# A change to a kernel

A Trainium2 kernel in raw Bass. Each change is traced through the code before it is run; then its result is given, and at the end why.

## The inputs

From the reference program:

~~~python
kernel_name = 'mk_decoder_postln_d1_seqx_r4_8bd3c4'
~~~

The reference program's inputs, by name, type and shape:

~~~text
x: float32 [4, 512, 512]
fside_BxS2xS2_0: float32 [4, 512, 512]
ctx_1024: float32 [4, 512, 256]
L0_attn_q_a_w: float32 [384, 512]
L0_attn_q_a_ln_w: float32 [384]
L0_attn_q_b_w: float32 [3072, 384]
L0_attn_kv_a_w: float32 [192, 512]
L0_attn_kv_a_ln_w: float32 [128]
L0_attn_kv_b_w: float32 [4096, 128]
L0_attn_o_w: float32 [512, 2048]
L0_ffn_Wg: float32 [8, 512, 512]
L0_ffn_Wu: float32 [8, 512, 512]
L0_ffn_Wd: float32 [8, 512, 512]
L0_ffn_Wr: float32 [512, 8]
L0_ffn_temperature: float32 [1]
~~~

## The kernel

This version passes the check below. Parts that the changes do not touch are left out, as marked.

~~~python
from contextlib import ExitStack
import numpy as np
import concourse.bass as bass
from concourse import mybir
# ... lines 5 to 10 stand in the diff
P = 128
B, S, D = 4, 512, 512
H, NOPE, ROPE, VD = 16, 128, 64, 128
QL, KL = 384, 128
QB = S // P
NT = B * QB
KD = D // P
KQ = QL // P
NP = H // 2
E, FF = 8, 512
KF = FF // P
INNER = 256
RMS_EPS, LN_EPS, Q_EPS, QMAX = 1e-6, 1e-5, 1e-6, 127.0
SCALE = float(NOPE + ROPE) ** -0.5
MASKED = -1e30
ROUND = 1.5 * 2.0 ** 23
SWAP = [(i + 16) % 32 for i in range(32)]
SEEN = [(q + 1) * P for q in range(QB)]
def past(engine, semaphore, count):
    if not (isinstance(count, int) and count == 0):
        engine.wait_ge(semaphore, count)
class Chain:
    def __init__(self, engine, semaphore, base=0):
        self.engine, self.semaphore, self.base, self.n = engine, semaphore, base, 0
    def link(self, instruction):
        self.n += 1
        instruction.then_inc(self.semaphore, 1)
        self.engine.wait_ge(self.semaphore, self.base + self.n)
class Space:
    def __init__(self, nc, stack):
        self.nc, self.stack = nc, stack
    def sb(self, name, shape, dtype=F32):
        return self.stack.enter_context(self.nc.sbuf_tensor(name, shape, dtype))
    def psum(self, name, shape, dtype=F32):
        return self.stack.enter_context(self.nc.psum_tensor(name, shape, dtype))
    def sem(self, name):
        return self.stack.enter_context(self.nc.semaphore(name))
    def banks(self, name, n):
        return [self.psum(f"{name}{i}", [P, 512]) for i in range(n)]
def split_matmul(nc, out, w_hi, w_lo, x_hi, x_lo, start, stop):
    nc.tensor.matmul(out, w_hi, x_hi, start=start, stop=False)
    nc.tensor.matmul(out, w_hi, x_lo, start=False, stop=False)
    return nc.tensor.matmul(out, w_lo, x_hi, start=False, stop=stop)
def latent_phase(nc, g, io):
    with ExitStack() as stack:
# ... lines 56 to 72 left out
        nt = m.sb("newton", [P, QB, 2])
# ... lines 74 to 78 left out
        turned = m.banks("turned_bank", 3)
# ... lines 80 to 89 left out
        root_ready = m.sem("root_ready")
        normed = m.sem("normed")
# ... lines 92 to 100 left out
        dve_step = m.sem("lat_dve_step")
        block = stack.enter_context(nc.Block())
        @block.sync
        def _(sp):
            sp.dma_start(wa[:], io["w_a"].rearrange("(k p) n -> p k n", p=P)).then_inc(weights_in, 16)
            sp.dma_start(wr[:], io["w_kr"].rearrange("(k p) n -> p k n", p=P)).then_inc(weights_in, 16)
            xt_view = io["x_t"].rearrange("b (k p) n -> b p k n", p=P)
            sp.dma_start(x_t[:], xt_view[0]).then_inc(x_in, 16)
            for dst, name in ((g.ident, "ident"), (mask_in, "mask"), (g.cos, "cos"), (g.sin, "sin"), (g.ones, "ones")):
                sp.dma_start(dst[:], io[name]).then_inc(consts_in, 16)
            sp.dma_start(kv_gain[:], io["kv_ln"].partition_broadcast(P)).then_inc(consts_in, 16)
            sp.dma_start(g.q_gain[:], io["q_ln"]).then_inc(consts_in, 16)
            sp.dma_start(g.res[:], io["x"].rearrange("b (t p) n -> p (b t) n", p=P)).then_inc(consts_in, 16)
            with sp.Fori(1, B) as b:
                sp.wait_ge(x_split, b)
                sp.dma_start(x_t[:], xt_view[bass.ts(b, 1)].rearrange("b p k n -> (b p) k n")).then_inc(x_in, 16)
            sp.wait_ge(consts_in, 8 * 16)
        @block.scalar
        def _(act):
# ... lines 120 to 122 left out
            with act.Fori(0, B) as b:
# ... lines 124 to 133 left out
                for c in range(KQ + 1):
                    act.wait_ge(turn_mm, (KQ + 1) * b + c + 1)
                    bank = turned[c % 3]
                    dst = g.qn_hi[:, c, bass.ts(b, S)] if c < KQ else g.key_hi[:, bass.ts(b, S)]
# ... lines 138 to 141 left out
        def _(dve):
# ... lines 143 to 193 left out
        def _(pool):
            pool.wait_ge(consts_in, 8 * 16)
            with pool.Fori(0, B) as b:
                pool.wait_ge(rot_read, b + 1)
                nc.gpsimd.tensor_tensor(rot_swapped[:], rot_swapped[:], g.sin[:], ALU.mult).then_inc(pool_step, 1)
                pool.wait_ge(pool_step, b + 1)
                nc.gpsimd.tensor_tensor(rot[:], rot[:], rot_swapped[:], ALU.add).then_inc(rot_ready, 1)
# ... lines 201 to 224 left out
def attention_phase(nc, g, io):
    NS = 2 * B
    with ExitStack() as stack:
# ... lines 228 to 253 left out
        turned = m.banks("prob_bank", 2)
# ... lines 255 to 300 left out
        block = stack.enter_context(nc.Block())
# ... lines 302 to 480 left out
        def _(act):
# ... lines 482 to 492 left out
            def softmax(j, h, first_two):
                if not first_two:
                    act.wait_ge(turn_mm, 3 * (j - 1))
                for i, group in enumerate(GROUPS):
                    act.wait_ge(max_ready, NG * j + i + 1)
                    for q in group:
                        last = nc.scalar.activation(probs_at(h, q, 0, SEEN[q]), score_at(q), ACT.Exp,
                                                    bias=neg_max[:, h, q:q + 1], accum_out=row_sum[:, h, q:q + 1])
                    last.then_inc(exp_done, 1)
            def turn(j, parts):
# ... lines 503 to 537 left out
        def _(dve):
# ... lines 539 to 547 left out
            def front_one(kind, p, a, index):
                if kind == "wq":
                    dve.wait_ge(front_mm, index + 1)
                    src = front[:, 0:KQ * KL].rearrange("p (c n) -> p c n", c=KQ)
# ... lines 552 to 574 left out
            def normalise(j, h):
# ... lines 576 to 578 left out
                for q in range(QB):
                    row = probs_at(h, q, 0, SEEN[q])
                    last = nc.vector.tensor_scalar(row, row, row_inv[:, h, q:q + 1], None, ALU.mult)
                last.then_inc(probs_ready, 1)
            def turn(j, parts):
# ... lines 584 to 593 left out
            def add(n, b, tiles):
                for t in tiles:
                    bank = outp if t % 2 == 0 else mixed
                    row = g.res[:, b * QB + t, :]
# ... lines 598 to 643 left out
        def _(pool):
            def rope(n):
                pool.wait_ge(rope_read, n + 1)
                nc.gpsimd.tensor_tensor(rot_swapped[:], rot_swapped[:], g.sin[:], ALU.mult).then_inc(rope_swapped, 1)
                pool.wait_ge(rope_swapped, n + 1)
                nc.gpsimd.tensor_tensor(rot[:], rot[:], rot_swapped[:], ALU.add).then_inc(rope_turned, 1)
                pool.wait_ge(rope_hi, n + 1)
                nc.gpsimd.tensor_tensor(qr[64:P, 0, :], rot[0:64, :], qr[0:64, 0, :].bitcast(F32), ALU.subtract)
                nc.gpsimd.tensor_tensor(qr[0:64, 1, :], rot[64:P, :], qr[64:P, 1, :].bitcast(F32),
# ... lines 653 to 659 stand in the diff
    chain.link(last)
    nc.vector.memset(carry[:, 1:2], 0.0)
# ... lines 662 to 893 stand in the diff
        h_lo = m.sb("h_lo", [P, KF, S], F32R)
        silu = m.sb("silu", [P, S])
        h = m.sb("h", [P, S])
        wr = m.sb("router", [P, KD, E])
        wr_hi = m.sb("router_hi", [P, KD, E], F32R)
        wr_lo = m.sb("router_lo", [P, KD, E], F32R)
        temp = m.sb("temperature", [P, 1])
# ... lines 901 to 914 stand in the diff
        xturn_mm = m.sem("xturn_mm")
# ... lines 916 to 924 left out
        h_hi_ready = m.sem("h_hi_ready")
# ... lines 926 to 933 stand in the diff
        block = stack.enter_context(nc.Block())
        SPLITS = 2 * KF + 1
        def split_slices():
            for f in range(KF):
                for which in (0, 1):
                    yield which, slice(f * P, (f + 1) * P)
            yield 2, slice(0, D)
        @block.sync
        def _(sp):
# ... lines 943 to 950 stand in the diff
                    sp.dma_start(raw[i][:], views[i][bass.ts(e, 1)].rearrange("e p k n -> (e p) k n")).then_inc(w_in[i], 16)
                sp.wait_ge(w_ready, SPLITS * e)
                sp.dma_start(raw[2][:], views[2][bass.ts(e, 1)].rearrange("e p k n -> (e p) k n")).then_inc(w_in[2], 16)
            out = io["out"].rearrange("b (t p) n -> p (b t) n", p=P)
            for b in range(B):
                sp.wait_ge(normed, b + 1)
                sp.dma_start(out[:, b * QB:(b + 1) * QB, :], g.res[:, b * QB:(b + 1) * QB, :]).then_inc(out_done, 16)
            sp.wait_ge(out_done, 16 * B)
        @block.tensor
        def _(pe):
            for t in range(NT):
                bank = down[t % QB]
# ... lines 963 to 977 left out
            with pe.Fori(0, E) as e:
                for b in range(B):
                    turn = B * e + b
                    tokens = slice(b * S, (b + 1) * S)
                    for f in range(KF):
# ... lines 983 to 986 left out
                        for which, bank in ((0, gate[f % 2]), (1, up[f % 2])):
                            for k in range(KD):
                                cols = slice(f * P, (f + 1) * P)
# ... lines 990 to 1004 left out
        def _(act):
            for t in range(NT):
                act.wait_ge(xturn_mm, t + 1)
                nc.scalar.activation(x_hi[:, :, t * P:(t + 1) * P],
                                     down[t % QB][:].rearrange("p (k n) -> p k n", k=KD), ACT.Copy).then_inc(xturn_hi, 1)
            def split(e, after):
                for i, (which, cols) in enumerate(split_slices()):
                    if i < 2:
                        act.wait_ge(w_in[which], 16 * (e + 1))
                    elif which == 2:
                        act.wait_ge(w_in[2], 16 * (e + 1))
                    if after is not None:
                        if which == 2:
                            act.wait_ge(down_mm, B * QB * e)
                        elif which == 0:
                            act.wait_ge(gate_up_mm, B * KF * e - KF + i // 2 + 1)
                    nc.scalar.activation(w_hi[which][:, :, cols], raw[which][:, :, cols],
                                         ACT.Copy).then_inc(w_hi_ready, 1)
            def silus(e, b):
                for f in range(KF):
# ... lines 1025 to 1027 left out
                    nc.scalar.activation(silu[:], gate[f % 2][:], ACT.Silu).then_inc(silu_ready, 1)
                    act.wait_ge(h_ready, n + 3)
                    nc.scalar.activation(h_hi[:, f, :], h[:], ACT.Copy).then_inc(h_hi_ready, 1)
            split(0, None)
            act.wait_ge(logit_scaled, 1)
            nc.scalar.activation(r[1][:], r[0][:], ACT.Exp, scale=-1.0).then_inc(exp_ready, 1)
            act.wait_ge(near_ready, 1)
            nc.scalar.activation(r[1][:], r[0][:], ACT.Exp, scale=-1.0 / 0.1)
            nc.scalar.activation(r[2][:], r[0][:], ACT.Exp, scale=-1.0 / 0.3).then_inc(exp_ready, 1)
            with act.Fori(0, E - 1) as e:
                for b in range(B):
                    silus(e, b)
# ... lines 1040 to 1048 stand in the diff
            dve.wait_ge(router_in, 32)
            nc.vector.tensor_copy(wr_hi[:], wr[:]).then_inc(h_ready, 1)
            dve.wait_ge(h_ready, 1)
            nc.vector.tensor_tensor(wr_lo[:], wr[:], wr_hi[:].bitcast(F32), ALU.subtract).then_inc(h_ready, 1)
            chain.link(nc.vector.reciprocal(temp[:], temp[:]))
            for t in range(NT):
                dve.wait_ge(xturn_hi, t + 1)
# ... lines 1056 to 1067 stand in the diff
            dve.wait_ge(exp_ready, 1)
            chain.link(nc.vector.tensor_scalar(r[1][:], r[1][:], 1.0, None, ALU.add))
            chain.link(nc.vector.reciprocal(r[2][:], r[1][:]))
# ... lines 1071 to 1099 left out
            chain.link(nc.vector.tensor_tensor(fallback[:], fallback[:], none[:].unsqueeze(2).to_broadcast([P, NT, E]),
                                               ALU.mult))
            chain.link(nc.vector.tensor_scalar(none[:], none[:], -1.0, 1.0, ALU.mult, ALU.add))
            chain.link(nc.vector.tensor_tensor(weight[:], weight[:], none[:].unsqueeze(2).to_broadcast([P, NT, E]),
                                               ALU.mult))
# ... lines 1105 to 1111 stand in the diff
                        n = KF * turn + f
                        dve.wait_ge(silu_ready, n + 1)
                        nc.vector.tensor_tensor(h[:], up[f % 2][:], silu[:], ALU.mult).then_inc(h_ready, 1)
                        dve.wait_ge(h_hi_ready, n + 1)
                        nc.vector.tensor_tensor(h_lo[:, f, :], h[:], h_hi[:, f, :].bitcast(F32),
                                                ALU.subtract).then_inc(h_split, 1)
                        dve.wait_ge(h_split, n + 1)
                    for t in range(QB):
                        tile = b * QB + t
                        dve.wait_ge(down_mm, QB * turn + t + 1)
# ... lines 1122 to 1137 stand in the diff
        class g:
            res = m.sb("res", [P, NT, D])
            ident = m.sb("ident", [P, P])
# ... lines 1141 to 1147 stand in the diff
            g.sin = a.sb("sin", [P, S])
            g.q_gain = a.sb("q_gain", [P, KQ])
# ... lines 1150 to 1154 left out
            g.kr_lo = a.sb("kr_lo", [P, B * S], F32R)
            g.val_hi = a.sb("val_hi", [P, NT, KL], F32R)
# ... lines 1157 to 1162 stand in the diff
    half = ROPE // 2
    return np.concatenate([np.r_[q * 16:q * 16 + 16, half + q * 16:half + q * 16 + 16] for q in range(2)])
# ... lines 1165 to 1179 left out
def lay_out(inputs):
# ... lines 1181 to 1183 left out
    wq = a["L0_attn_q_b_w"].reshape(H, NOPE + ROPE, QL)
# ... lines 1185 to 1206 left out
def kernel(**inputs):
# ... lines 1208 to 1211 left out
    io = {k: nc.dram_tensor(f"in_{k}", v.shape, mybir.dt.from_np(v.dtype), kind="ExternalInput").ap()
          for k, v in arrays.items()}
    io["out"] = nc.dram_tensor("out_y", (B, S, D), F32, kind="ExternalOutput").ap()
# ... lines 1215 to 1217 left out
~~~

## The check

Each version is built for the chip and then run in the instruction-level simulator with its race detector on. The run must end, and the outputs must be finite and agree with the reference within bounds. A version can fail by a data race, a semaphore race, a deadlock, NaN or inf, wrong values, a read of memory that it has not written, or a refusal by the build. The simulator fills memory that was never written with NaN and refuses most reads of bytes that still belong to an earlier tile.

## Change 1, to the kernel above

~~~diff
--- before.py
+++ after.py
@@ -5,6 +5,7 @@
 F32 = mybir.dt.float32
 F32R = mybir.dt.float32r
 BF16 = mybir.dt.bfloat16
+I32 = mybir.dt.int32
 ALU = mybir.AluOpType
 ACT = mybir.ActivationFunctionType
 AX_X = mybir.AxisListType.X
@@ -653,7 +654,17 @@
                                         ALU.subtract).then_inc(rope_ready, 1)
             with pool.Fori(0, B * NP) as n:
                 rope(n)
-def norm_rows(nc, dve, chain, carry, rows, n, stats, mean_var, inv, newton, variance_ready, root_ready, count):
+def inverse_root(nc, chain, x, y, t):
+    xi, yi = x.bitcast(I32), y.bitcast(I32)
+    chain.link(nc.vector.tensor_scalar(yi, xi, 1, None, ALU.logical_shift_right))
+    chain.link(nc.vector.tensor_scalar(yi, yi, -1.0, float(0x5F3759DF), ALU.mult, ALU.add))
+    for _ in range(3):
+        chain.link(nc.vector.scalar_tensor_tensor(t, y, -0.5, y, ALU.mult, ALU.mult))
+        chain.link(nc.vector.tensor_tensor(t, t, x, ALU.mult))
+        chain.link(nc.vector.scalar_tensor_tensor(y, t, 1.5, y, ALU.add, ALU.mult))
+ROOT_LINKS = 11
+def norm_rows(nc, chain, space, rows, n):
+    stats, mean_var, inv, variance, t0, carry = space
     nc.vector.memset(carry[:, 0:1], 0.0)
     for t in range(n):
         last = nc.vector.bn_stats(stats[:, t, :], rows(t))
@@ -662,232 +673,269 @@
     for t in range(n):
         last = nc.vector.bn_aggr(mean_var[:, t, :], stats[:, t, :])
     chain.link(last)
-    chain.link(nc.vector.tensor_scalar(newton[:, 0:n], mean_var[:, 0:n, 1], LN_EPS, None, ALU.add))
-    dve.sem_inc(variance_ready, 1)
-    dve.wait_ge(root_ready, count)
-    chain.link(nc.vector.reciprocal(inv[:, 0:n], inv[:, 0:n]))
-    chain.link(nc.vector.tensor_tensor(newton[:, 0:n], newton[:, 0:n], inv[:, 0:n], ALU.mult))
-    chain.link(nc.vector.tensor_tensor(newton[:, 0:n], newton[:, 0:n], inv[:, 0:n], ALU.mult))
-    chain.link(nc.vector.tensor_scalar(newton[:, 0:n], newton[:, 0:n], -0.5, 1.5, ALU.mult, ALU.add))
-    chain.link(nc.vector.tensor_tensor(inv[:, 0:n], inv[:, 0:n], newton[:, 0:n], ALU.mult))
+    chain.link(nc.vector.tensor_scalar(variance[:], mean_var[:, :, 1], LN_EPS, None, ALU.add))
+    inverse_root(nc, chain, variance[:], inv[:], t0[:])
     for t in range(n):
         last = nc.vector.tensor_scalar(rows(t), rows(t), mean_var[:, t, 0:1], inv[:, t:t + 1],
                                        ALU.subtract, ALU.mult)
     return last
-NORM_STEPS = 8
+def norm_space(m, name):
+    return (m.sb(f"{name}_stats", [P, QB, 6]), m.sb(f"{name}_mean_var", [P, QB, 2]), m.sb(f"{name}_inv", [P, QB]),
+            m.sb(f"{name}_variance", [P, QB]), m.sb(f"{name}_t", [P, QB]), m.sb(f"{name}_carry", [P, 2]))
 def quant_phase(nc, g, io):
+    U = 2
     with ExitStack() as stack:
         m = Space(nc, stack)
-        w1 = m.sb("w1_rows", [P, KD, D])
-        w2 = m.sb("w2_rows", [P, KD, INNER])
-        xs = m.sb("xs", [P, QB, D])
-        ws = m.sb("ws", [P, KD, D])
-        hidden = m.sb("hidden", [P, QB, D])
-        gated = m.sb("gated", [P, QB, INNER])
-        amax = m.sb("amax", [P, 2, D])
-        top = m.sb("top", [P, 2, KD])
-        ratio = m.sb("ratio", [P, KD])
-        root = m.sb("root", [P, KD])
-        tiny = m.sb("tiny", [P, KD])
-        factor = m.sb("factor", [P, 2, KD])
-        diag = m.sb("diag", [P, 2, KD, P])
-        rowmax = m.sb("rowmax", [P, 2, KD])
-        step = m.sb("step", [P, 2, KD])
-        per = m.sb("per", [P, 2, KD])
-        xq = m.sb("xq", [P, QB, D], BF16)
-        wq = m.sb("wq", [P, KD, D], BF16)
-        xq_t = m.sb("xq_t", [P, KD, S], BF16)
-        wq_t = m.sb("wq_t", [P, KD, D], BF16)
-        wstep = m.sb("wstep", [P, D])
-        stats = m.sb("stats", [P, NT, 6])
-        mean_var = m.sb("mean_var", [P, NT, 2])
-        inv = m.sb("inv", [P, NT])
-        newton = m.sb("norm_newton", [P, NT])
-        round_bias = m.sb("round_bias", [P, 1])
-        top_bank = m.banks("top_bank", 2)
-        spread = m.banks("spread_bank", 2)
-        turned = [m.psum(f"qturn_bank{i}", [P, 1024], BF16) for i in range(2)]
-        out = m.psum("qout_bank", [P, 512])
-        step_bank = m.psum("step_bank", [P, 512])
-        w_in = m.sem("w_in")
-        amax_ready = m.sem("amax_ready")
-        top_mm = m.sem("top_mm")
-        ratio_ready = m.sem("ratio_ready")
-        qroot_ready = m.sem("qroot_ready")
-        diag_ready = m.sem("diag_ready")
-        spread_mm = m.sem("spread_mm")
-        scaled = m.sem("scaled")
-        rounded = m.sem("rounded")
-        quantised = m.sem("quantised")
-        qturn_mm = m.sem("qturn_mm")
-        qturn_read = m.sem("qturn_read")
-        step_mm = m.sem("step_mm")
-        step_read = m.sem("step_read")
-        qout_mm = m.sem("qout_mm")
-        qout_read = m.sem("qout_read")
-        silu_done = m.sem("silu_done")
-        batch_done = m.sem("batch_done")
-        variance_ready = m.sem("variance_ready")
-        nroot_ready = m.sem("nroot_ready")
+        both = range(U)
+        w1 = [m.sb(f"w1_rows{u}", [P, KD, D]) for u in both]
+        w2 = [m.sb(f"w2_rows{u}", [P, KD, INNER]) for u in both]
+        hidden = [m.sb(f"hidden{u}", [P, QB, D]) for u in both]
+        gated = [m.sb(f"gated{u}", [P, QB, INNER]) for u in both]
+        amax = [m.sb(f"amax{u}", [P, 2, D]) for u in both]
+        diag = [m.sb(f"diag{u}", [P, 2, KD, P]) for u in both]
+        rows = [m.sb(f"s_rows{u}", [P, 2, D]) for u in both]
+        quant = [m.sb(f"quantised{u}", [P, 2, QB, D], BF16) for u in both]
+        quant_t = [m.sb(f"quantised_t{u}", [P, 2, KD, D], BF16) for u in both]
+        wstep = [m.sb(f"w_scale_rows{u}", [P, D]) for u in both]
+        top = [m.sb(f"top{u}", [P, 2, KD]) for u in both]
+        ratio = [m.sb(f"ratio{u}", [P, KD]) for u in both]
+        root = [m.sb(f"root{u}", [P, KD]) for u in both]
+        tiny = [m.sb(f"tiny{u}", [P, KD]) for u in both]
+        factor = [m.sb(f"factor{u}", [P, 2, KD]) for u in both]
+        rowmax = [m.sb(f"rowmax{u}", [P, 2, KD]) for u in both]
+        step = [m.sb(f"step{u}", [P, 2, KD]) for u in both]
+        per = [m.sb(f"per{u}", [P, 2, KD]) for u in both]
+        norm = [norm_space(m, f"norm{u}") for u in both]
+        round_bias = m.sb("round_bias", [P, 2])
+        bank = [m.banks(f"quant_bank{u}_", 4) for u in both]
+        def sems(name):
+            return [m.sem(f"{name}{u}") for u in both]
+        w_in, amax_ready, top_mm, diag_ready = sems("qw_in"), sems("amax_ready"), sems("top_mm"), sems("diag_ready")
+        spread_mm, rows_copied, scaled, per_ready = sems("spread_mm"), sems("rows_copied"), sems("scaled"), sems("per_ready")
+        rounded, clamped, quantised = sems("rounded"), sems("clamped"), sems("quantised")
+        qturn_mm, qturn_read = sems("qturn_mm"), sems("qturn_read")
+        step_mm, step_read, qout_mm, qout_read = sems("step_mm"), sems("step_read"), sems("qout_mm"), sems("qout_read")
+        silu_done, gate_done, res_added, batch_done = sems("silu_done"), sems("gate_done"), sems("res_added"), sems("batch_done")
+        weights_used = sems("weights_used")
         dve_step = m.sem("quant_dve_step")
         block = stack.enter_context(nc.Block())
         LINEARS = ((0, w1, KD), (1, w2, INNER // P))
-        TURNS = 2 * sum(n for _, _, n in LINEARS)
+        ROUNDS = B // U
+        def halves(n):
+            return [range(c, min(c + 2, n)) for c in range(0, n, 2)]
+        READS = 2 * sum(len(halves(n)) for _, _, n in LINEARS)
+        def reads_before(i, side):
+            return 2 * len(halves(KD)) * i + side * len(halves(LINEARS[i][2]))
         @block.sync
         def _(sp):
-            def load(b):
-                for w, name in ((w1, "w_gate_up"), (w2, "w_down")):
-                    view = io[name].rearrange("b (t p) n -> b p t n", p=P)[bass.ts(b, 1)]
-                    sp.dma_start(w[:], view.rearrange("b p t n -> (b p) t n")).then_inc(w_in, 16)
+            def load(c):
+                for u in both:
+                    for w, name in ((w1, "w_gate_up"), (w2, "w_down")):
+                        view = io[name].rearrange("b (t p) n -> b p t n", p=P)[bass.ds(c * U + u, 1)]
+                        sp.dma_start(w[u][:], view.rearrange("b p t n -> (b p) t n")).then_inc(w_in[u], 16)
             load(0)
-            with sp.Fori(1, B) as b:
-                sp.wait_ge(batch_done, b)
-                load(b)
+            for i, name in enumerate(("w_g", "w_u", "w_d")):
+                sp.dma_start(g.raw[i][:], io[name][0].rearrange("(k p) n -> p k n", p=P)).then_inc(g.expert_in[i], 16)
+            with sp.Fori(1, ROUNDS) as c:
+                for u in both:
+                    sp.wait_ge(batch_done[u], c)
+                load(c)
         @block.scalar
         def _(act):
-            act.wait_ge(variance_ready, 1)
-            nc.scalar.activation(inv[:], newton[:], ACT.Sqrt).then_inc(nroot_ready, 1)
-            with act.Fori(0, B) as b:
+            with act.Fori(0, ROUNDS) as c:
                 for i, w, n in LINEARS:
-                    act.wait_ge(ratio_ready, 2 * b + i + 1)
-                    nc.scalar.activation(root[:, 0:n], ratio[:, 0:n], ACT.Sqrt).then_inc(qroot_ready, 1)
-                    for side, data in ((0, xs), (1, ws)):
-                        act.wait_ge(scaled, 4 * b + 2 * i + side + 1)
-                        for t in range(QB):
-                            row = data[:, t, 0:n * P]
-                            last = nc.scalar.activation(row, row, ACT.Identity, bias=round_bias[:],
-                                                        scale=per[:, side, t:t + 1])
-                        last.then_inc(rounded, 1)
-                    act.wait_ge(step_mm, 2 * b + i + 1)
-                    nc.scalar.activation(wstep[:], step_bank[:], ACT.Copy).then_inc(step_read, 1)
-                    for c in range(n):
-                        act.wait_ge(qturn_mm, TURNS * b + (0, 2 * KD)[i] + c + 1)
-                        nc.scalar.activation(xq_t[:, c, :], turned[0][:, 0:S], ACT.Copy).then_inc(qturn_read, 1)
+                    width = n * P
+                    for u in both:
+                        for side in range(2):
+                            act.wait_ge(spread_mm[u], 2 * (2 * c + i) + side + 1)
+                            nc.scalar.activation(rows[u][:, side, 0:width], bank[u][2 + side][:, 0:width],
+                                                 ACT.Copy).then_inc(rows_copied[u], 1)
+                    for side in range(2):
+                        for u in both:
+                            data = hidden[u] if side == 0 else w[u]
+                            act.wait_ge(per_ready[u], 2 * (2 * c + i) + side + 1)
+                            for t in range(QB):
+                                row = data[:, t, 0:width]
+                                last = nc.scalar.activation(row, row, ACT.Identity, bias=round_bias[:, 0:1],
+                                                            scale=per[u][:, side, t:t + 1])
+                            last.then_inc(rounded[u], 1)
+                        for u in both:
+                            data = hidden[u] if side == 0 else w[u]
+                            act.wait_ge(clamped[u], 2 * (2 * c + i) + side + 1)
+                            nc.scalar.activation(quant[u][:, side, :, 0:width], data[:, :, 0:width], ACT.Identity,
+                                                 bias=round_bias[:, 1:2]).then_inc(quantised[u], 1)
+                        for u in both:
+                            for h, tiles in enumerate(halves(n)):
+                                act.wait_ge(qturn_mm[u], READS * c + reads_before(i, side) + h + 1)
+                                src = bank[u][2 * side + h][:].bitcast(BF16).rearrange("p (k n) -> p k n", k=2)
+                                nc.scalar.activation(quant_t[u][:, side, tiles[0]:tiles[-1] + 1, :],
+                                                     src[:, 0:len(tiles), :], ACT.Copy).then_inc(qturn_read[u], 1)
+                    for u in both:
+                        act.wait_ge(step_mm[u], 2 * c + i + 1)
+                        nc.scalar.activation(wstep[u][:], bank[u][0][:], ACT.Copy).then_inc(step_read[u], 1)
                     if i == 0:
-                        for t in range(QB):
-                            act.wait_ge(qout_read, 2 * QB * b + t + 1)
-                            nc.scalar.activation(gated[:, t, :], hidden[:, t, 0:INNER], ACT.Silu).then_inc(silu_done, 1)
-                act.wait_ge(variance_ready, b + 2)
-                nc.scalar.activation(inv[:, 0:QB], newton[:, 0:QB], ACT.Sqrt).then_inc(nroot_ready, 1)
+                        for u in both:
+                            act.wait_ge(qout_read[u], 2 * QB * c + QB)
+                            nc.scalar.activation(gated[u][:], hidden[u][:, :, 0:INNER], ACT.Silu).then_inc(silu_done[u], 1)
         @block.vector
         def _(dve):
             start = Chain(dve, dve_step)
-            start.link(nc.vector.memset(round_bias[:], ROUND))
-            last = norm_rows(nc, dve, start, g.carry, lambda t: g.res[:, t, :], NT, stats, mean_var, inv, newton,
-                             variance_ready, nroot_ready, 1)
-            start.link(last)
-            BATCH = 46
-            with dve.Fori(0, B) as b:
-                chain = Chain(dve, dve_step, start.n + b * BATCH)
-                res = g.res[:, bass.ts(b, QB), :]
+            nc.vector.memset(round_bias[:, 0:1], ROUND)
+            start.link(nc.vector.memset(round_bias[:, 1:2], -ROUND))
+            LINKS = U * (2 * (3 + ROOT_LINKS) + 1 + 2 * (10 + ROOT_LINKS))
+            with dve.Fori(0, ROUNDS) as c:
+                chain = Chain(dve, dve_step, start.n + c * LINKS)
+                def tile(u, t, n=1):
+                    return g.res[:, bass.ds((c * U + u) * QB + t, n), :]
+                for u in both:
+                    chain.link(norm_rows(nc, chain, norm[u], lambda t: tile(u, t), QB))
                 for i, w, n in LINEARS:
-                    x = res if i == 0 else gated[:]
                     width = n * P
-                    dve.wait_ge(w_in, 32 * (b + 1))
-                    for side, data in ((0, x), (1, w[:])):
-                        nc.vector.tensor_reduce(amax[:, side, 0:width], data.rearrange("p t k -> p k t"), AX_X,
-                                                ALU.max, apply_absolute_value=True).then_inc(amax_ready, 1)
-                    dve.wait_ge(top_mm, 2 * (2 * b + i) + 2)
+                    def source(u, side):
+                        return w[u][:] if side else tile(u, 0, QB) if i == 0 else gated[u][:]
+                    for side in (1, 0):
+                        for u in both:
+                            if side:
+                                dve.wait_ge(w_in[u], 32 * (c + 1))
+                            elif i == 1:
+                                dve.wait_ge(gate_done[u], c + 1)
+                            nc.vector.tensor_reduce(amax[u][:, side, 0:width],
+                                                    source(u, side).rearrange("p t k -> p k t"), AX_X, ALU.max,
+                                                    apply_absolute_value=True).then_inc(amax_ready[u], 1)
+                    for u in both:
+                        dve.wait_ge(top_mm[u], 2 * (2 * c + i) + 2)
+                        for side in range(2):
+                            last = nc.vector.tensor_reduce(
+                                top[u][:, side, 0:n], bank[u][side][:, 0:width].rearrange("p (k q) -> p k q", k=n),
+                                AX_X, ALU.max)
+                        chain.link(last)
+                        chain.link(nc.vector.tensor_scalar(top[u][:, :, 0:n], top[u][:, :, 0:n], Q_EPS, None, ALU.max))
+                        chain.link(nc.vector.reciprocal(tiny[u][:, 0:n], top[u][:, 1, 0:n]))
+                        chain.link(nc.vector.tensor_tensor(ratio[u][:, 0:n], top[u][:, 0, 0:n], tiny[u][:, 0:n], ALU.mult))
+                        inverse_root(nc, chain, ratio[u][:, 0:n], root[u][:, 0:n], tiny[u][:, 0:n])
+                        chain.link(nc.vector.tensor_tensor(tiny[u][:, 0:n], ratio[u][:, 0:n], root[u][:, 0:n], ALU.mult))
+                        chain.link(nc.vector.tensor_scalar(factor[u][:, 1, 0:n], tiny[u][:, 0:n], Q_EPS, None, ALU.max))
+                        nc.vector.reciprocal(factor[u][:, 0, 0:n], factor[u][:, 1, 0:n]).then_inc(scaled[u], 1)
+                        dve.wait_ge(scaled[u], 3 * (2 * c + i) + 1)
+                        for side in range(2):
+                            for k in range(n):
+                                last = nc.vector.tensor_scalar(diag[u][:, side, k, :], g.ident[:],
+                                                               factor[u][:, side, k:k + 1], None, ALU.mult)
+                            last.then_inc(diag_ready[u], 1)
                     for side in range(2):
-                        last = nc.vector.tensor_reduce(
-                            top[:, side, 0:n], top_bank[side][:, 0:width].rearrange("p (k q) -> p k q", k=n),
-                            AX_X, ALU.max)
-                    chain.link(last)
-                    chain.link(nc.vector.tensor_scalar(top[:, :, 0:n], top[:, :, 0:n], Q_EPS, None, ALU.max))
-                    chain.link(nc.vector.reciprocal(tiny[:, 0:n], top[:, 1, 0:n]))
-                    nc.vector.tensor_tensor(ratio[:, 0:n], top[:, 0, 0:n], tiny[:, 0:n],
-                                            ALU.mult).then_inc(ratio_ready, 1)
-                    dve.wait_ge(qroot_ready, 2 * b + i + 1)
-                    chain.link(nc.vector.reciprocal(tiny[:, 0:n], root[:, 0:n]))
-                    chain.link(nc.vector.tensor_tensor(tiny[:, 0:n], tiny[:, 0:n], ratio[:, 0:n], ALU.mult))
-                    chain.link(nc.vector.tensor_tensor(tiny[:, 0:n], tiny[:, 0:n], root[:, 0:n], ALU.add))
-                    chain.link(nc.vector.tensor_scalar(factor[:, 1, 0:n], tiny[:, 0:n], 0.5, Q_EPS, ALU.mult, ALU.max))
-                    chain.link(nc.vector.reciprocal(factor[:, 0, 0:n], factor[:, 1, 0:n]))
-                    for side in range(2):
-                        for k in range(n):
-                            last = nc.vector.tensor_scalar(diag[:, side, k, :], g.ident[:],
-                                                           factor[:, side, k:k + 1], None, ALU.mult)
-                        last.then_inc(diag_ready, 1)
-                    for side, data, dst in ((0, x, xs), (1, w[:], ws)):
-                        dve.wait_ge(spread_mm, 2 * (2 * b + i) + side + 1)
-                        for t in range(QB):
-                            last = nc.vector.tensor_tensor(dst[:, t, 0:width], data[:, t, :],
-                                                           spread[side][:, 0:width], ALU.mult)
-                        chain.link(last)
-                        chain.link(nc.vector.tensor_reduce(rowmax[:, side, :], dst[:, :, 0:width], AX_X, ALU.max,
-                                                           apply_absolute_value=True))
-                        chain.link(nc.vector.tensor_scalar(rowmax[:, side, :], rowmax[:, side, :], Q_EPS, None, ALU.max))
-                        chain.link(nc.vector.tensor_scalar(step[:, side, :], rowmax[:, side, :], 1.0 / QMAX, None,
-                                                           ALU.mult))
-                        nc.vector.reciprocal(per[:, side, :], step[:, side, :]).then_inc(scaled, 1)
-                    dve.wait_ge(spread_mm, 2 * (2 * b + i) + 2)
-                    for t in range(KD):
-                        last = nc.vector.tensor_scalar(diag[:, 0, t, :], g.ident[:], step[:, 1, t:t + 1], None, ALU.mult)
-                    last.then_inc(diag_ready, 1)
-                    for side, data, dst in ((0, xs, xq), (1, ws, wq)):
-                        dve.wait_ge(rounded, 4 * b + 2 * i + side + 1)
-                        v = data[:, :, 0:width]
-                        chain.link(nc.vector.tensor_scalar(v, v, ROUND - QMAX, ROUND + QMAX, ALU.max, ALU.min))
-                        nc.vector.tensor_scalar(dst[:, :, 0:width], v, -ROUND, None, ALU.add).then_inc(quantised, 1)
-                    for c in range(n):
-                        dve.wait_ge(qturn_mm, TURNS * b + (0, 2 * KD)[i] + n + c + 1)
-                        nc.vector.tensor_copy(wq_t[:, c, :], turned[1][:, 0:D]).then_inc(qturn_read, 1)
-                    dve.wait_ge(step_read, 2 * b + i + 1)
+                        for u in both:
+                            if side == 0:
+                                dve.wait_ge(rows_copied[u], 2 * (2 * c + i) + 1)
+                                row = rows[u][:, 0, 0:width]
+                                last = nc.vector.tensor_tensor(
+                                    hidden[u][:, :, 0:width], source(u, 0),
+                                    row.unsqueeze(1).to_broadcast([P, QB, width]), ALU.mult)
+                                last.then_inc(scaled[u], 1)
+                                dve.wait_ge(scaled[u], 3 * (2 * c + i) + 2)
+                            else:
+                                dve.wait_ge(scaled[u], 3 * (2 * c + i) + 3)
+                            data = hidden[u] if side == 0 else w[u]
+                            chain.link(nc.vector.tensor_reduce(rowmax[u][:, side, :], data[:, :, 0:width], AX_X, ALU.max,
+                                                               apply_absolute_value=True))
+                            chain.link(nc.vector.tensor_scalar(step[u][:, side, :], rowmax[u][:, side, :], Q_EPS,
+                                                               1.0 / QMAX, ALU.max, ALU.mult))
+                            nc.vector.reciprocal(per[u][:, side, :], step[u][:, side, :]).then_inc(per_ready[u], 1)
+                        for u in both:
+                            data = (hidden[u] if side == 0 else w[u])[:, :, 0:width]
+                            dve.wait_ge(rounded[u], 2 * (2 * c + i) + side + 1)
+                            nc.vector.tensor_scalar(data, data, ROUND - QMAX, ROUND + QMAX, ALU.max,
+                                                    ALU.min).then_inc(clamped[u], 1)
+                    for u in both:
+                        dve.wait_ge(clamped[u], 2 * (2 * c + i) + 2)
+                        for t in range(KD):
+                            last = nc.vector.tensor_scalar(diag[u][:, 0, t, :], g.ident[:], step[u][:, 1, t:t + 1],
+                                                           None, ALU.mult)
+                        last.then_inc(diag_ready[u], 1)
                     for t in range(QB):
-                        dve.wait_ge(qout_mm, 2 * QB * b + QB * i + t + 1)
-                        nc.vector.scalar_tensor_tensor(hidden[:, t, :], out[:], step[:, 0, t:t + 1], wstep[:],
-                                                       ALU.mult, ALU.mult).then_inc(qout_read, 1)
-                    dve.wait_ge(qout_read, 2 * QB * b + QB * (i + 1))
-                    if i == 0:
-                        dve.wait_ge(silu_done, QB * (b + 1))
-                        chain.link(nc.vector.tensor_tensor(gated[:], gated[:], hidden[:, :, INNER:], ALU.mult))
-                    else:
-                        chain.link(nc.vector.tensor_tensor(res, res, hidden[:], ALU.add))
-                last = norm_rows(nc, dve, chain, g.carry, lambda t: g.res[:, bass.ds(b * QB + t, 1), :], QB, stats, mean_var,
-                                 inv, newton, variance_ready, nroot_ready, b + 2)
-                last.then_inc(batch_done, 1)
-                assert chain.n == BATCH, chain.n
+                        for u in both:
+                            if t == 0:
+                                dve.wait_ge(step_read[u], 2 * c + i + 1)
+                            dve.wait_ge(qout_mm[u], 2 * QB * c + QB * i + t + 1)
+                            nc.vector.scalar_tensor_tensor(hidden[u][:, t, :], bank[u][1 + t % 3][:],
+                                                           step[u][:, 0, t:t + 1], wstep[u][:], ALU.mult,
+                                                           ALU.mult).then_inc(qout_read[u], 1)
+                for u in both:
+                    dve.wait_ge(res_added[u], c + 1)
+                    last = norm_rows(nc, chain, norm[u], lambda t: tile(u, t), QB)
+                    last.then_inc(batch_done[u], 1)
+                for u in both:
+                    dve.wait_ge(batch_done[u], c + 1)
+                assert chain.n == LINKS
+        @block.gpsimd
+        def _(pool):
+            with pool.Fori(0, ROUNDS) as c:
+                for i, w, n in LINEARS:
+                    width = n * P
+                    for u in both:
+                        pool.wait_ge(rows_copied[u], 2 * (2 * c + i) + 2)
+                        pool.wait_ge(scaled[u], 3 * (2 * c + i) + 2)
+                        for t in range(KD):
+                            last = nc.gpsimd.tensor_tensor(w[u][:, t, :], w[u][:, t, :], rows[u][:, 1, 0:width], ALU.mult)
+                        last.then_inc(scaled[u], 1)
+                    for u in both:
+                        if i == 0:
+                            pool.wait_ge(silu_done[u], c + 1)
+                            nc.gpsimd.tensor_tensor(gated[u][:], gated[u][:], hidden[u][:, :, INNER:],
+                                                    ALU.mult).then_inc(gate_done[u], 1)
+                        else:
+                            for t in range(QB):
+                                pool.wait_ge(qout_read[u], 2 * QB * c + QB + t + 1)
+                                row = g.res[:, bass.ds((c * U + u) * QB + t, 1), :]
+                                last = nc.gpsimd.tensor_tensor(row, row, hidden[u][:, t:t + 1, :], ALU.add)
+                            last.then_inc(res_added[u], 1)
         @block.tensor
         def _(pe):
-            with pe.Fori(0, B) as b:
+            with pe.Fori(0, ROUNDS) as c:
                 for i, w, n in LINEARS:
                     width = n * P
+                    for u in both:
+                        pe.wait_ge(amax_ready[u], 2 * (2 * c + i) + 2)
+                        for side in range(2):
+                            for k in range(n):
+                                last = nc.tensor.transpose(bank[u][side][:, k * P:(k + 1) * P],
+                                                           amax[u][:, side, k * P:(k + 1) * P], g.ident[:])
+                            last.then_inc(top_mm[u], 1)
+                    for u in both:
+                        for side in range(2):
+                            pe.wait_ge(diag_ready[u], 3 * (2 * c + i) + side + 1)
+                            nc.tensor.matmul(bank[u][2 + side][:, 0:width], g.ones[:], diag[u][:, side, 0:n, :],
+                                             start=True, stop=True).then_inc(spread_mm[u], 1)
                     for side in range(2):
-                        pe.wait_ge(amax_ready, 2 * (2 * b + i) + side + 1)
-                        for k in range(n):
-                            last = nc.tensor.transpose(top_bank[side][:, k * P:(k + 1) * P],
-                                                       amax[:, side, k * P:(k + 1) * P], g.ident[:])
-                        last.then_inc(top_mm, 1)
-                    for side in range(2):
-                        pe.wait_ge(diag_ready, 3 * (2 * b + i) + side + 1)
-                        nc.tensor.matmul(spread[side][:, 0:width], g.ones[:], diag[:, side, 0:n, :],
-                                         start=True, stop=True).then_inc(spread_mm, 1)
-                    pe.wait_ge(diag_ready, 3 * (2 * b + i) + 3)
-                    nc.tensor.matmul(step_bank[:], g.ones[:], diag[:, 0, :, :], start=True, stop=True).then_inc(step_mm, 1)
-                    for side, data in ((0, xq), (1, wq)):
-                        pe.wait_ge(quantised, 2 * (2 * b + i) + side + 1)
-                        for c in range(n):
-                            if (i, side, c) != (0, 0, 0):
-                                pe.wait_ge(qturn_read, TURNS * b + (0, 2 * KD)[i] + side * n + c)
-                            for t in range(QB):
-                                last = nc.tensor.transpose(turned[side][:, t * P:(t + 1) * P],
-                                                           data[:, t, c * P:(c + 1) * P], g.ident_b[:])
-                            last.then_inc(qturn_mm, 1)
-                    pe.wait_ge(qturn_read, TURNS * b + (0, 2 * KD)[i] + 2 * n)
+                        for u in both:
+                            pe.wait_ge(quantised[u], 2 * (2 * c + i) + side + 1)
+                            for h, tiles in enumerate(halves(n)):
+                                out = bank[u][2 * side + h][:].bitcast(BF16)
+                                for k in tiles:
+                                    for t in range(QB):
+                                        at = (k % 2) * D + t * P
+                                        last = nc.tensor.transpose(out[:, at:at + P],
+                                                                   quant[u][:, side, t, k * P:(k + 1) * P], g.ident_b[:])
+                                last.then_inc(qturn_mm[u], 1)
+                    for u in both:
+                        pe.wait_ge(diag_ready[u], 3 * (2 * c + i) + 3)
+                        pe.wait_ge(qturn_read[u], READS * c + reads_before(i, 1) + len(halves(n)))
+                        nc.tensor.matmul(bank[u][0][:], g.ones[:], diag[u][:, 0, :, :], start=True,
+                                         stop=True).then_inc(step_mm[u], 1)
                     for t in range(QB):
-                        if (i, t) != (0, 0):
-                            pe.wait_ge(qout_read, 2 * QB * b + QB * i + t)
-                        for c in range(n):
-                            last = nc.tensor.matmul(out[:], xq_t[:, c, t * P:(t + 1) * P], wq_t[:, c, :],
-                                                    start=c == 0, stop=c == n - 1)
-                        last.then_inc(qout_mm, 1)
+                        for u in both:
+                            if t == 3:
+                                pe.wait_ge(qout_read[u], 2 * QB * c + QB * i + 1)
+                            for k in range(n):
+                                last = nc.tensor.matmul(bank[u][1 + t % 3][:], quant_t[u][:, 0, k, t * P:(t + 1) * P],
+                                                        quant_t[u][:, 1, k, :], start=k == 0, stop=k == n - 1)
+                            last.then_inc(qout_mm[u], 1)
 def expert_phase(nc, g, io):
     lower, upper, centre = 0.5 - float(np.log(4.0 / 3.0)), 0.5, 1.0 / float(np.e)
     with ExitStack() as stack:
         m = Space(nc, stack)
         x_hi = m.sb("xt_hi", [P, KD, NT * P], F32R)
         x_lo = m.sb("xt_lo", [P, KD, NT * P], F32R)
-        raw = [m.sb(f"raw_{k}", [P, KD, FF]) for k in ("gate", "up", "down")]
+        raw = g.raw
         w_hi = [m.sb(f"hi_{k}", [P, KD, FF], F32R) for k in ("gate", "up", "down")]
         w_lo = [m.sb(f"lo_{k}", [P, KD, FF], F32R) for k in ("gate", "up", "down")]
         h_hi = m.sb("h_hi", [P, KF, S], F32R)
@@ -901,14 +949,11 @@
         weight = m.sb("weight", [P, NT, E])
         r = [m.sb(f"route{i}", [P, NT, E]) for i in range(5)]
         rs = [m.sb(f"route_sum{i}", [P, NT]) for i in range(3)]
-        stats = m.sb("stats2", [P, NT, 6])
-        mean_var = m.sb("mean_var2", [P, NT, 2])
-        inv = m.sb("inv2", [P, NT])
-        newton = m.sb("norm_newton2", [P, NT])
+        norm = norm_space(m, "norm_out")
         gate = m.banks("gate_bank", 2)
         up = m.banks("up_bank", 2)
         down = m.banks("down_bank", QB)
-        w_in = [m.sem(f"{k}_in") for k in ("gate", "up", "down")]
+        w_in = g.expert_in
         router_in = m.sem("router_in")
         w_hi_ready = m.sem("w_hi_ready")
         w_ready = m.sem("w_ready")
@@ -926,8 +971,6 @@
         h_split = m.sem("h_split")
         down_mm = m.sem("down_mm")
         down_added = m.sem("down_added")
-        variance_ready = m.sem("variance2_ready")
-        root_ready = m.sem("root2_ready")
         normed = m.sem("normed2")
         out_done = m.sem("out_done")
         dve_step = m.sem("expert_dve_step")
@@ -943,8 +986,6 @@
             views = [io[k].rearrange("e (k p) n -> e p k n", p=P) for k in ("w_g", "w_u", "w_d")]
             sp.dma_start(wr[:], io["w_router"].rearrange("(k p) e -> p k e", p=P)).then_inc(router_in, 16)
             sp.dma_start(temp[:], io["temperature"].partition_broadcast(P)).then_inc(router_in, 16)
-            for i in range(3):
-                sp.dma_start(raw[i][:], views[i][0]).then_inc(w_in[i], 16)
             with sp.Fori(1, E) as e:
                 sp.wait_ge(w_ready, SPLITS * e - 1)
                 for i in range(2):
@@ -1040,9 +1081,6 @@
                 split(e + 1, True)
             for b in range(B):
                 silus(E - 1, b)
-            for b in range(B):
-                act.wait_ge(variance_ready, b + 1)
-                nc.scalar.activation(inv[:, 0:QB], newton[:, 0:QB], ACT.Sqrt).then_inc(root_ready, 1)
         @block.vector
         def _(dve):
             chain = Chain(dve, dve_step)
@@ -1056,12 +1094,6 @@
                 tile = slice(t * P, (t + 1) * P)
                 nc.vector.tensor_tensor(x_lo[:, :, tile], down[t % QB][:].rearrange("p (k n) -> p k n", k=KD),
                                         x_hi[:, :, tile].bitcast(F32), ALU.subtract).then_inc(xturn_lo, 1)
-            def split(e):
-                for i, (which, cols) in enumerate(split_slices()):
-                    dve.wait_ge(w_hi_ready, SPLITS * e + i + 1)
-                    nc.vector.tensor_tensor(w_lo[which][:, :, cols], raw[which][:, :, cols],
-                                            w_hi[which][:, :, cols].bitcast(F32), ALU.subtract).then_inc(w_ready, 1)
-            split(0)
             dve.wait_ge(logit_mm, 1)
             nc.vector.tensor_scalar(r[0][:], gate[0][:, 0:NT * E].rearrange("p (t e) -> p t e", e=E), temp[:, 0:1],
                                     None, ALU.mult).then_inc(logit_scaled, 1)
@@ -1105,7 +1137,7 @@
             chain.link(nc.vector.tensor_tensor(weight[:], weight[:], fallback[:], ALU.add))
             chain.link(nc.vector.tensor_reduce(rs[0][:], weight[:], AX_X, ALU.add))
             row_scale(weight, rs[0])
-            def batches(e):
+            def batches(e, last_expert):
                 for b in range(B):
                     turn = B * e + b
                     for f in range(KF):
@@ -1122,16 +1154,25 @@
                         row = g.res[:, tile, :]
                         nc.vector.scalar_tensor_tensor(row, down[t][:], weight[:, tile, bass.ds(e, 1)], row,
                                                        ALU.mult, ALU.add).then_inc(down_added, 1)
+                    if last_expert:
+                        dve.wait_ge(down_added, QB * (turn + 1))
+                        last = norm_rows(nc, chain, norm, lambda t: g.res[:, b * QB + t, :], QB)
+                        last.then_inc(normed, 1)
+                        dve.wait_ge(normed, b + 1)
             with dve.Fori(0, E - 1) as e:
-                batches(e)
-                split(e + 1)
-            batches(E - 1)
-            dve.wait_ge(down_added, QB * B * E)
-            for b in range(B):
-                last = norm_rows(nc, dve, chain, g.carry, lambda t: g.res[:, b * QB + t, :], QB, stats, mean_var, inv, newton,
-                                 variance_ready, root_ready, b + 1)
-                chain.link(last)
-                dve.sem_inc(normed, 1)
+                batches(e, False)
+            batches(E - 1, True)
+        @block.gpsimd
+        def _(pool):
+            def split(e):
+                for i, (which, cols) in enumerate(split_slices()):
+                    for k in range(KD):
+                        pool.wait_ge(w_hi_ready, SPLITS * e + i + 1)
+                        last = nc.gpsimd.tensor_tensor(w_lo[which][:, k, cols], raw[which][:, k, cols],
+                                                       w_hi[which][:, k, cols].bitcast(F32), ALU.subtract)
+                    last.then_inc(w_ready, 1)
+            with pool.Fori(0, E) as e:
+                split(e)
 def build(nc, io):
     with ExitStack() as stack:
         m = Space(nc, stack)
@@ -1141,7 +1182,6 @@
             ident_b = m.sb("ident_b", [P, P], BF16)
             mask = m.sb("mask", [P, P], BF16)
             ones = m.sb("ones", [P, P])
-            carry = m.sb("carry", [P, 2])
         with ExitStack() as inner:
             a = Space(nc, inner)
             g.cos = a.sb("cos", [P, S])
@@ -1157,6 +1197,8 @@
             g.val_lo = a.sb("val_lo", [P, NT, KL], F32R)
             latent_phase(nc, g, io)
             attention_phase(nc, g, io)
+        g.raw = [m.sb(f"raw_{k}", [P, KD, FF]) for k in ("gate", "up", "down")]
+        g.expert_in = [m.sem(f"{k}_in") for k in ("gate", "up", "down")]
         quant_phase(nc, g, io)
         expert_phase(nc, g, io)
 def rotary_order():
~~~

### Trace

1. Hunks in order.
 - `I32` is added.
 - `inverse_root` replaces the ScalarE square root, and `norm_rows` takes a `space` tuple.
 - `quant_phase` is rewritten: two batches per trip (U = 2, ROUNDS = 2), four PSUM banks per u, per-u semaphores, a Pool block, and an early load of `g.raw`.
 - In `expert_phase`, `raw` and `w_in` come from `g`, the weight split moves to Pool, and the norm moves into the last expert.
 - `g.carry` goes. `g.raw` and `g.expert_in` are created after attention.

2. `inverse_root`: is the arithmetic right and legal? The shift is a raw-bit operation on int32 with integer immediate 1. The next op computes `yi * -1.0 + 0x5F3759DF` in fp32. The Trainium skill's VectorE page says integers are exact only below 2^24, so the seed loses about 64 units, which is harmless. Each round computes t = -0.5y², t·x, then y(t+1.5), which is Newton for 1/sqrt(x). Three rounds reach fp32 level. Every op is linked, giving 2 + 3·3 = 11 = `ROOT_LINKS`. Inputs are positive: variance + 1e-5, and a ratio of values clamped at Q_EPS.

3. Chain count. `norm_rows` links stats, aggr, variance and 11, so 14. The first call is linked outside (15) and the second uses `batch_done` (14), which gives 29 per u. Each linear links top, max, reciprocal, ratio, 11, tiny, factor and two sides of two, which is 10 + 11 = 21. The total is 2·(29 + 42) = 142, equal to `LINKS` = 2·(28 + 1 + 42). The assertion holds, and bases 1 and 143 continue correctly.

4. Space. Quant holds 16+8+16+8+8+8+8+16+16+4 = 108 KiB, plus about 34 for `res` and the constants and 24 for `raw`, far below 208. Expert keeps the same 24 KiB of `raw` and shrinks its statistics. PSUM in quant is 8 banks exactly.

5. `scaled[u]` has three incrementers per linear, k = 2c+i. DVE gives 3k+1 (factor reciprocal). DVE gives 3k+2 (`hidden` product). Pool gives 3k+3, only after `pool.wait_ge(scaled[u], 3k + 2)`. Can Pool's increment meet a DVE wait early? No: DVE waits for 3k+3 on side 1 before the next linear's 3k+4. For k = 0, 1 and 3 the values are 1,2,3 / 4,5,6 / 10,11,12, strictly ordered.

6. Banks, for each u.
 - Top transposes write banks 0 and 1 after `amax_ready` 2k+2. That DVE op follows the previous linear's `qout_read` ops and the `step_read` wait, so ACT's read of bank 0 and DVE's read of bank 1 are over.
 - Spread writes banks 2 and 3, and ACT copies them (`rows_copied`).
 - Side 0 turned tiles go to banks 0 and 1. They need `quantised`, which follows `per_ready` and so DVE's top reduction.
 - Side 1 goes to banks 2 and 3, after ACT's own row copies.
 - The step matmul on bank 0 waits for all turn reads: with READS = 6 and c = 0 the counts are 0+2+2 = 4 and 5+1 = 6; with c = 1 they are 10 and 12.
 - Output uses 1 + t%3 = 1,2,3,1, and t = 3 waits `qout_read >= 8c+4i+1`, the t = 0 read.

 No two engines meet in a bank.

7. bf16 views: `bank[:].bitcast(BF16)` is 1024 wide, and `at = (k%2)*512 + t*128` fills it for n = 4 and n = 2. Output dtype equals input dtype, runs are even and aligned, so the PSUM page's pairing rule for bf16 transposes leaves every element in place. ACT reads exactly the written half-banks.

8. Is `hidden[u]` overwritten too early? With i = 0, DVE writes it, ACT rounds, DVE clamps and ACT reads it into `quant`. DVE then rewrites it from PSUM after `qout_mm`, which depends on that read. ACT reads its first half (`silu_done`), and Pool reads the second (`gate_done`). With i = 1, DVE writes columns 0:256 only after `gate_done >= c+1`. Pool reads the final rows at `qout_read >= 8c+4+t+1`, and the next trip starts after `res_added`. The line `dve.wait_ge(gate_done[u], c + 1)` closes this.

9. `w[u]`: the DMA is awaited by DVE (32(c+1)). Pool scales it after DVE's amax read, through `scaled`. DVE reduces it at 3k+3, ACT rounds, DVE clamps and ACT quantises. Pool works elementwise with every core on its own partitions. Reload waits `batch_done[u] >= 1` for both u, downstream of all readers. `rows` side 1 is read by Pool only, and ACT's next write follows DVE's later `diag_ready`, behind 3k+3.

10. `diag`: side 0 is rewritten with the steps after `rows_copied` 2k+1, hence after spread side 0. The next linear rewrites it after `step_read`. `diag_ready` values are 3k+1, 3k+2, 3k+3, as PE waits. `quant` is rewritten after ACT itself saw `qturn_mm`. `quant_t` for i = 1 is rewritten after ACT waited `qout_read >= 8c+4`, and for the next trip through DVE's work.

11. Could the engines wait in a circle? ACT rounds u = 0 and 1 before either `clamped` wait, and DVE issues both `per_ready` before `rounded`. Pool's side 1 product needs only `rows_copied` 2 and `scaled` 2, both earlier. PE's t = 3 needs a DVE read whose `step_read` ACT posts before its silu. Everything advances.

12. `g.raw` loading: the DMAs are issued in the quant block, after attention's storage is freed, and may land after the block ends. Its semaphores live in the outer stack, and ACT's split waits `w_in[which] >= 16(e+1)` before reading. The next load waits for `w_ready`, so no two increments overlap.

13. Split on Pool: `w_lo` is written after `w_hi_ready`. ACT posts that after `gate_up_mm >= 16(e+1) - 4 + f + 1` style waits, or `down_mm`, so PE's old reads should be over. `w_ready` still climbs by 9 per expert, and at 8 the gate and up raws are free. Earlier, `split(0)` followed `x_lo` on DVE. PE's waits for `x_lo` and for gate bank 0 after the logits lie in left-out lines. The logits themselves need all `x_lo`, and the old `split(0)` stood before DVE's logit read, so `w_ready` never guarded that bank.

14. Last expert: turn = 28+b, with the wait `down_added >= 4(turn+1)`, up to 128. The norm then touches only this batch's rows. `normed` reaches b+1 and SP stores. The Fori trips contain no chain links, so the chain count stays static.

15. Names: an SBUF tensor and a semaphore both carry `quantised0`. The Trainium skill does not say whether that clashes, and the kinds are separate objects. Uses of `g.carry` in unseen lines cannot be checked.

16. Weighing: no ordered pair was found open. The riskiest access is Pool's product on `w[u]` beside DVE and ACT, closed by `dve.wait_ge(scaled[u], 3 * (2 * c + i) + 3)`. The remaining doubt is the integer immediates of the shift and the shared name. The forecast is that the version passes.

Verdict before the run: it passes the check (chance of passing: 80 in 100).

### Result

The version passed the check.

## Why change 1 passed

A near version deadlocked:

~~~text
DeadlockException: Deadlock detected!
simulate(): machine quiescent with 43 timeline(s) still parked — deadlock:
  core 0 I-4493: parked on SemWait { wait: SyncWait { sync_type: semaphore, id: 162, ant_name: Some("spread_mm0"), wait_mode: sem_ge_reg, wait_value: None, wait_reg: Some("Activation_tmp_4490") }, receive_overhead_ns: 8 }
  core 0 I-4686: parked on SemWait { wait: SyncWait { sync_type: semaphore, id: 198, ant_name: Some("quant_dve_step"), wait_mode: sem_ge_reg, wait_value: None, wait_reg: Some("DVE_tmp_4683") }, receive_overhead_ns: 7 }
[cut]
~~~

From that version to this one:

~~~diff
--- before.py
+++ after.py
@@ -783,5 +783,5 @@
             nc.vector.memset(round_bias[:, 0:1], ROUND)
             start.link(nc.vector.memset(round_bias[:, 1:2], -ROUND))
-            LINKS = U * (2 * (3 + ROOT_LINKS) + 2 * (2 + ROOT_LINKS + 4) + 4 * 3 + 2)
+            LINKS = U * (2 * (3 + ROOT_LINKS) + 1 + 2 * (10 + ROOT_LINKS))
             with dve.Fori(0, ROUNDS) as c:
                 chain = Chain(dve, dve_step, start.n + c * LINKS)
@@ -866,5 +866,5 @@
                 for u in both:
                     dve.wait_ge(batch_done[u], c + 1)
-                print("links", chain.n, LINKS)
+                assert chain.n == LINKS
         @block.gpsimd
         def _(pool):
~~~

The easiest place to break is the chain's semaphore base. `chain = Chain(dve, dve_step, start.n + c * LINKS)` starts each trip from `LINKS`, and `link` waits for `base + n`. So `LINKS` must equal the increments that one trip makes. The rule comes from the code.

Per u, a trip links 29 times in the two norms (15 and 14) and 21 times in each of two linears. That is 71, or 142 for both. The passing line gives 2·(28 + 1 + 42) = 142, and `assert chain.n == LINKS` holds it at build.

The near version's formula gives 2·(28 + 34 + 12 + 2) = 152. Its first trip starts at base 1 and runs, leaving `quant_dve_step` at 143. The second trip starts at base 153, so its first link raises the count to 144 and waits for 154, which nothing supplies. The message shows DVE parked on `quant_dve_step`. ScalarE is parked on `spread_mm0`, likely because DVE never reaches the second trip's `diag_ready`. The wait values are in registers and are not printed. The `print` in place of the assert let that mismatch be built.

The other risks close too: the increments of `scaled` are strictly ordered, two from DVE and then one from Pool in each linear, and the reused banks are ordered as step 6 traces, by `amax_ready`, `quantised`, `qturn_read` and `qout_read`.

On a chip. No chip run of this version is shown, and a pass in the simulator leaves that open.

The trace in hindsight. The forecast was right. Step 3 decided it: 29 + 42 per u, 142 in all, with bases 1 and 143, which is the count that the near version got wrong. The recounts agree: 108 KiB for the large quant buffers, `READS` 6 with turn waits 4, 6, 10 and 12, and `down_added` up to 128.

The pass settles for the build and the simulator the doubts of steps 15 and 16: the name `quantised0` shared by a tensor and a semaphore, the shift's immediate, and any unseen use of `g.carry`. Step 13 rested partly on PE waits in left-out lines and said so.

To carry over. When a loop's semaphore waits start from a hand-written count per trip, recount every increment of one trip and compare it with that constant, because a surplus does no harm in the first trip and stops the second.
